# A change to a kernel

A Trainium2 kernel in raw Bass. Each change is traced through the code before it is run; then its result is given, and at the end why.

## The inputs

The reference program's inputs, by name, type and shape:

~~~text
x: float32 [8, 256, 128]
ctx_1024: float32 [8, 256, 128]
L0_attn_W_qkv: float32 [384, 128]
L0_attn_b_qkv: float32 [384]
L0_attn_W_out: float32 [128, 128]
L0_attn_b_out: float32 [128]
L0_xattn_Wq: float32 [128, 128]
L0_xattn_bq: float32 [128]
L0_xattn_Wk: float32 [128, 128]
L0_xattn_bk: float32 [128]
L0_xattn_Wv: float32 [128, 128]
L0_xattn_bv: float32 [128]
L0_ffn_scores: float32 [512, 8]
L0_ffn_expert_weights: float32 [512, 2]
L0_ffn_top_experts: int32 [512, 2]
L0_ffn_w1: float32 [128, 1024]
L0_ffn_w2: float32 [1024, 128]
L1_attn_W_qkv: float32 [384, 128]
L1_attn_b_qkv: float32 [384]
L1_xattn_Wq: float32 [128, 128]
L1_xattn_bq: float32 [128]
L1_xattn_Wk: float32 [128, 128]
L1_xattn_bk: float32 [128]
L1_xattn_Wv: float32 [128, 128]
L1_xattn_bv: float32 [128]
L1_xattn_Wo: float32 [128, 128]
L1_xattn_bo: float32 [128]
L1_ffn_routing_token: float32 [128]
L1_ffn_gamma_l: float32 [128]
L1_ffn_w1_l: float32 [64, 128]
L1_ffn_b1_l: float32 [64]
L1_ffn_w2_l: float32 [128, 64]
L1_ffn_b2_l: float32 [128]
L1_ffn_gamma_h: float32 [128]
L1_ffn_w1_h: float32 [512, 128]
L1_ffn_b1_h: float32 [512]
L1_ffn_w2_h: float32 [128, 512]
L1_ffn_b2_h: float32 [128]
~~~

## The kernel

This version passes the check below. Parts that the changes do not touch are left out, as marked.

~~~python
import concourse.bass as bass
from concourse import mybir
from contextlib import ExitStack
import numpy as np
fp32 = mybir.dt.float32
bf16 = mybir.dt.bfloat16
int32 = mybir.dt.int32
ALU = mybir.AluOpType
ACT = mybir.ActivationFunctionType
AX = mybir.AxisListType
B, S, D = 8, 256, 128
# ... lines 12 to 17 stand in the diff
L = 4
FT = 4
NF = 8
NC = 5
KEFF = 144.0
TOPK = 128
NEVER = -3e38
TOP_HALVES_AHEAD = (3, 1)
# ... lines 26 to 29 left out
LN2 = float(np.log(2.0))
# ... lines 31 to 34 left out
AHEAD_C = 3
SELF = (0, 2)
def build(nc, t):
    ctx = ExitStack()
    with ctx:
        def sb(name, shape, dt=fp32):
            return ctx.enter_context(nc.sbuf_tensor(name + "_sb", shape, dt))
        def ps(name, shape, dt=fp32):
            return ctx.enter_context(nc.psum_tensor(name, shape, dt))
        def sem(name):
            return ctx.enter_context(nc.semaphore(name))
        x_all = sb("x_all", [P, B * NT, D])
        ctxT = sb("ctxT", [P, B * S])
# ... lines 48 to 54 stand in the diff
        stats = sb("stats", [P, 2, NT, 6])
        mv = sb("mv", [P, 2, NT, 2])
        rstd = sb("rstd", [P, 2, NT])
        xn = sb("xn", [P, 2, NT, D])
        xnT = sb("xnT", [P, 2, S])
# ... lines 60 to 66 stand in the diff
        probT = sb("probT", [P, 8, NT, S])
        uT = sb("uT", [P, 2, NG, S])
        den_inv = sb("den_inv", [P, NT, H])
        o_tok = sb("o_tok", [P, 2, NT, D])
        oT = sb("oT", [P, 2, S])
        k_ctx = sb("k_ctx", [P, B * S])
        v_ctx = sb("v_ctx", [P, B, NT, D])
# ... lines 74 to 96 left out
        z_rstd = sb("z_rstd", [P, B, NT])
        s_junk = sb("s_junk", [P, D])
        rnorm = sb("rnorm", [P, B, NT])
        xr = sb("xr", [P, 2, NT, D])
        xrT = sb("xrT", [P, B * S])
        d_w1 = sb("d_w1", [P, NC, P])
        d_b1 = sb("d_b1", [P, NC])
# ... lines 104 to 113 stand in the diff
        s_row = row()
        shifted = row()
        e_row = row()
        k_inv = sb("k_inv", [B, S])
        min_junk = row()
        level = sb("level", [B, 2])
        exponent = sb("exponent", [B, 1], int32)
# ... lines 121 to 123 left out
        at_one = row()
        n_at_one = sb("n_at_one", [B, 1])
        place = row()
        highest = row()
        inv_level = sb("inv_level", [B, 1])
        score = row()
        work = [row(), row()]
# ... lines 131 to 148 stand in the diff
            sem("stats_ready"), sem("mv_ready"), sem("rstd_step"), sem("rstd_ready"), sem("xn_ready"))
# ... lines 150 to 156 stand in the diff
        s2_psum, exp_ready, pv_psum, uT_ready = sem("s2_psum"), sem("exp_ready"), sem("pv_psum"), sem("uT_ready")
        u_psum, inv_ready, o_ready = sem("u_psum"), sem("inv_ready"), sem("o_ready")
        oT_psum, oT_ready, y_psum = sem("oT_psum"), sem("oT_ready"), sem("y_psum")
        biased, x_ready = sem("biased"), sem("x_ready")
        causal_step = sem("causal_step")
        sc_psum, mask_step, negmax1_ready, bias_ready, prob_ready = (
            sem("sc_psum"), sem("mask_step"), sem("negmax1_ready"), sem("bias_ready"), sem("prob_ready"))
        probT_psum, probT_ready, o1_psum, inv1_ready, x_mid = (
            sem("probT_psum"), sem("probT_ready"), sem("o1_psum"), sem("inv1_ready"), sem("x_mid"))
        f_in, f_stats_ready, f_mv_ready, f_rstd_ready, f_xn_ready = (
            sem("f_in"), sem("f_stats_ready"), sem("f_mv_ready"), sem("f_rstd_ready"), sem("f_xn_ready"))
        f_xnT_psum, f_xnT_ready, f_h_psum, f_h_ready, f_y_psum, f_wsum_ready, f_x = (
            sem("f_xnT_psum"), sem("f_xnT_ready"), sem("f_h_psum"), sem("f_h_ready"), sem("f_y_psum"), sem("f_wsum_ready"), sem("f_x"))
        d_in, d_folded, s_tok_ready, z_stats_ready, z_mv_ready, z_ready, rn_step, rn_ready = (
            sem("d_in"), sem("d_folded"), sem("s_tok_ready"), sem("z_stats_ready"), sem("z_mv_ready"), sem("z_ready"), sem("rn_step"), sem("rn_ready"))
        xr_ready, xrT_psum, xrT_ready, light_bias = sem("xr_ready"), sem("xrT_psum"), sem("xrT_ready"), sem("light_bias")
        d_h_psum, d_h_ready, d_y_psum, light_done, heavy_copied, heavy_ready = (
            sem("d_h_psum"), sem("d_h_ready"), sem("d_y_psum"), sem("light_done"), sem("heavy_copied"), sem("heavy_ready"))
        shift_step, top_step, pick_step, score_step = sem("shift_step"), sem("top_step"), sem("pick_step"), sem("score_step")
        s_row_psum, s_row_ready, chain, shifted_ready, e_ready = (
            sem("s_row_psum"), sem("s_row_ready"), sem("chain"), sem("shifted_ready"), sem("e_ready"))
        weight_ready, w_psum, w_ready, x_final = (
            sem("weight_ready"), sem("w_psum"), sem("w_ready"), sem("x_final"))
        out_done = [sem(f"out_done{i}") for i in range(4)]
        block = ctx.enter_context(nc.Block())
        MANY = (0, B)
        def has(n, lo):
            return lo <= n < lo + B
        def prepared(i, lo):
            if lo == 0 and i + 3 < B + AHEAD:
                return i + 3
            if lo == B and lo + AHEAD_C <= i + 3 < lo + B:
                return item(i + 3)
            return None
        def v_count(n):
            return n + 1 if n < B else max(B, n + 1 - B)
        def in_middle(n):
            return B + AHEAD <= n < 3 * B + AHEAD_C
# ... lines 195 to 202 left out
            return m if m < B else m + 2 * B
        def batch(n):
            return n % B if n < 2 * B else (n + FT // NT) % B
        def tiles(n):
            return slice(NT * batch(n), NT * batch(n) + NT)
        def last_tiles(b):
            return tiles(3 * B + b)
# ... lines 210 to 215 stand in the diff
            return s1_ps[b % 2][:, 0, :].rearrange("p (t d) -> p t d", d=D)
        def light_bank(b):
            return (prep_ps, out_ps2)[b % 2][:, 0, :].rearrange("p (t d) -> p t d", d=D)
        def split(eng, m):
            n, u = m, m % 2
            eng.wait_ge(part1_ready, n + 1)
            eng.tensor_tensor(rest[:, :, :], qkf[:, u], parts[:, u, :, 0, :], ALU.subtract).then_inc(rest_ready, 1)
            eng.tensor_tensor(parts[:, u, :, 1, :], qkf[:, u], parts[:, u, :, 0, :], ALU.subtract).then_inc(rest_ready, 1)
            eng.wait_ge(rest_ready, 2 * n + 2)
            eng.tensor_tensor(parts[:, u, :, 2, :], rest[:, :, :], parts[:, u, :, 1, :], ALU.subtract).then_inc(parts_ready, 1)
            eng.wait_ge(parts_ready, n + 1)
        @block.sync
        def _(sp):
            def load_x(c):
                tiles = slice(4 * c, 4 * c + 4)
                sp.dma_start(x_all[:, tiles, :], t["x"].rearrange("b (t p) d -> p (b t) d", p=P)[:, tiles, :]).then_inc(x_in[c], 16)
            load_x(0)
            sp.dma_start(w_att[:, 0:1, :, :], t["w_att"][0:1].rearrange("l w p d -> p l w d")).then_inc(w_in, 16)
# ... lines 234 to 243 stand in the diff
            def load_ctx(part):
                half = slice(part * B * S // 2, (part + 1) * B * S // 2)
                sp.dma_start(ctxT[:, half], t["ctxT"][:, half]).then_inc(ctx_in[part], 16)
            load_ctx(0)
            def load_for_later(i):
                if i == -2:
                    load_ctx(1)
# ... lines 251 to 253 left out
                if i == 0:
                    sp.dma_start(w_att[:, 2:L, :, :], t["w_att"][2:L].rearrange("l w p d -> p l w d")).then_inc(w_rest_in, 16)
                if i == 3:
                    sp.dma_start(f_w1[:, :, :], t["f_w1"]).then_inc(f_in, 16)
                    sp.dma_start(f_ew[:, :, :], t["f_ew"]).then_inc(f_in, 16)
                if i == 4:
                    sp.dma_start(f_w2[:, :, :], t["f_w2"]).then_inc(f_in, 16)
                if i == 5:
                    for dst, name in ((d_w1[:, :, :], "d_w1"), (d_b1[:, :], "d_b1"), (gamma[:, :], "gamma")):
                        sp.dma_start(dst, t[name]).then_inc(d_in, 16)
                if i == 6:
# ... lines 265 to 296 stand in the diff
                sp.dma_start(t["out"].rearrange("b (t p) d -> p (b t) d", p=P)[:, two, :], x_all[:, two, :]).then_inc(out_done[c], 16)
            for c in range(4):
                sp.wait_ge(out_done[c], 16)
        @block.gpsimd
        def _(pool):
            pool.memset(ident[:, :], 0.0).then_inc(pool_const, 1)
            pool.memset(minus_half[:, :], -0.5).then_inc(pool_const, 1)
            pool.wait_ge(pool_const, 2)
            pool.affine_select(out=ident[:, :], in_=ident[:, :], compare_op=ALU.not_equal, fill=1.0, base=0,
                               pattern=[[-1, P]], channel_multiplier=1).then_inc(pool_const, 1)
            pool.wait_ge(pool_const, 3)
            pool.tensor_copy(ident_bf[:, :], ident[:, :]).then_inc(pool_const, 1)
            pool.memset(causal[:, :], 0.0).then_inc(causal_step, 1)
# ... lines 310 to 315 stand in the diff
                pool.tensor_scalar(rstd[:, u, :], mv[:, u, :, 1], EPS, None, ALU.add).then_inc(rstd_step, 1)
                pool.wait_ge(rstd_step, n + 1)
                pool.tensor_tensor(rstd[:, u, :], rstd[:, u, :], minus_half[:, 0:NT], ALU.pow).then_inc(rstd_ready, 1)
            def add_bias(m):
                n = item(m)
                l = n // B
                if m == 0:
# ... lines 323 to 325 left out
                pool.tensor_tensor(x2, x2, b_vo[:, l, 1:2, :].broadcast_to([P, NT, D]), ALU.add).then_inc(biased, 1)
            def v_ctx_bias(b):
                pool.wait_ge(kv_copied, 2 * b + 2)
                pool.tensor_tensor(v_ctx[:, b], v_ctx[:, b], b_vo[:, 1, 0:1, :].broadcast_to([P, NT, D]), ALU.add).then_inc(v_ctx_ready, 1)
            def z_norms(b):
# ... lines 331 to 347 left out
                pool.tensor_tensor(x2, x2, d_b2[:, 1:2, :].broadcast_to([P, NT, D]), ALU.add).then_inc(light_bias, 1)
# ... lines 349 to 353 left out
            for lo in MANY:
                if lo == B:
                    for n in range(B, 3 * B + AHEAD_C):
                        rstd_step_(n)
                        if n == B + 6:
                            f_rstd_step()
                for n in range(lo, lo + B):
# ... lines 361 to 366 stand in the diff
                        split(pool, n)
                    if lo == 0 and B // 2 > n - 3 >= 0:
                        v_ctx_bias(2 * (n - 3))
                        v_ctx_bias(2 * (n - 3) + 1)
            for b in range(3, B):
                z_norms(b)
            for b in range(B):
                pool.wait_ge(heavy_copied, b + 1)
                h2 = heavy[:, NT * b:NT * b + NT, :]
                pool.tensor_tensor(h2, h2, d_b2[:, 0:1, :].broadcast_to([P, NT, D]), ALU.add).then_inc(heavy_ready, 1)
        @block.scalar
        def _(act):
            def exps(n, h):
                c = H * n + h
                act.wait_ge(s2_psum, c + 1)
                if c >= 8:
                    act.wait_ge(pv_psum, c // G - 1)
                act.activation(probT[:, c % 8], s2_ps[c % 2][:, :, :], ACT.Exp, scale=DH ** -0.5).then_inc(exp_ready, 1)
            def xnT_copy(n):
                bank = pv_ps[0] if in_middle(n) else prep_ps
                act.wait_ge(xnT_psum, n + 1)
                if n >= 2:
                    if (n - 2) // B == 1:
                        act.wait_ge(qk_psum, n - 1)
                    else:
                        act.wait_ge(v_psum, v_count(n - 2))
                act.activation(xnT[:, n % 2, :], bank[:, 0, :], ACT.Copy).then_inc(xnT_ready, 1)
# ... lines 394 to 405 left out
            def kv_copy(b):
                act.wait_ge(kv_psum, b + 1)
                act.activation(k_ctx[:, S * b:S * b + S], s2_ps[b % 2][:, 0, :], ACT.Identity,
                               bias=b_qk[:, 1, 1:2]).then_inc(kv_copied, 1)
                act.activation(v_ctx[:, b].rearrange("p t d -> p (t d)"), s2_ps[b % 2][:, 1, :], ACT.Copy).then_inc(kv_copied, 1)
            def max_copy(n, hf):
                act.wait_ge(maxT_psum, 2 * n + hf + 1)
                if n >= 2:
                    act.wait_ge(max_in[(n - 2) % 3][hf], 16 * ((n - 2) // 3 + 1))
                act.activation(maxrow[:, n % 2, hf, :], prep_bf[0:8, 0, 0:S], ACT.Copy).then_inc(maxT_ready, 1)
# ... lines 416 to 428 stand in the diff
            def hidden(q, f):
                c = NC * q + f
                act.wait_ge(d_h_psum, c + 1)
                if q >= 2:
                    act.wait_ge(d_y_psum, 4 * (q - 1))
                act.activation(d_hT[:, q % 2, f, :], up_bank(c), ACT.Gelu, bias=d_b1[:, f:f + 1]).then_inc(d_h_ready, 1)
            def oT_copy(n):
# ... lines 436 to 438 left out
                act.activation(oT[:, n % 2, :], out_ps[:, 0:S], ACT.Copy).then_inc(oT_ready, 1)
            def softmax_exps(n):
# ... lines 441 to 444 left out
                for k in range(NT):
                    w = P if n >= 2 * B and k == 0 else S
                    act.activation(prob[:, r % 2, k, 0:w], s1_ps[r % 2][:, k, 0:w], ACT.Exp, bias=negbias[:, r % 2, k:k + 1],
                                   scale=D ** -0.5, accum_out=den[:, r % 2, k:k + 1]).then_inc(prob_ready, 1)
            def probT_copy(n):
# ... lines 450 to 454 left out
                act.activation(probT1[:, r % 2, 0:w], s2_ps[r % 2][:, :, :].rearrange("p t q -> p (t q)")[:, 0:w],
                               ACT.Copy).then_inc(probT_ready, 1)
            def f_xnT_copy():
                act.wait_ge(f_xnT_psum, 1)
                act.activation(f_xnT[:, :], prep_ps[:, :, :].rearrange("p t q -> p (t q)"), ACT.Copy).then_inc(f_xnT_ready, 1)
            def expert_gelus(first, end):
                for f in range(first, end):
                    act.wait_ge(f_h_psum, f + 1)
                    act.activation(f_hT[:, f, :], s2_ps[f % 2][:, :, :].rearrange("p t q -> p (t q)"),
                                   ACT.Gelu_apprx_tanh).then_inc(f_h_ready, 1)
            for lo in MANY:
# ... lines 466 to 494 left out
                for i in steps_of(lo):
                    x = prepared(i, lo)
                    for h in range(H):
                        if has(i, lo):
                            exps(i, h)
                        if i == 2 * B and h in UP_AT:
                            if ups == 0:
                                act.wait_ge(d_in, 96)
                                act.wait_ge(s2_psum, 2 * H * B)
                            hidden(0, ups)
                            ups += 1
                        if h == 3 and has(i, lo):
                            max_copy(i, 1)
                        if h == 4 and has(i, lo):
                            place_max(i, 1)
                        if h == 1 and has(i - 1, lo):
                            u_copy(i - 1, 1)
                        if h == 3 and x is not None:
                            xnT_copy(x)
                        if h in KV_AT.get(i, ()):
                            kv_copy(kv_done)
# ... lines 516 to 522 stand in the diff
                        if h == 12 and has(i + 1, lo):
                            place_max(i + 1, 0)
                        if h == 11 and has(i - 1, lo):
                            oT_copy(i - 1)
                        if h == 0 and lo == B and has(i - 3, lo):
                            xrT_copy(i - 3 - B)
            def shift_exp(j):
                act.wait_ge(shifted_ready, j + 1)
                act.activation(e_row[:, :], shifted[:, :], ACT.Exp).then_inc(e_ready, 1)
            def branch_copies(q):
                for b in (2 * q, 2 * q + 1):
                    act.wait_ge(d_y_psum, 2 * b + 1)
                    act.activation(heavy[:, NT * b:NT * b + NT, :], heavy_bank(b), ACT.Copy).then_inc(heavy_copied, 1)
                    act.wait_ge(d_y_psum, 2 * b + 2)
                    act.activation(x_all[:, last_tiles(b), :], light_bank(b), ACT.Copy).then_inc(light_done, 1)
            for q in range(4):
                for f in range(NC):
                    if (q, f) == SHIFT_AT:
                        shift_exp(1)
                    if q >= 1:
                        hidden(q, f)
                if q == 0:
                    xrT_copy(B - 1)
                    shift_exp(0)
                if q >= 1:
                    branch_copies(q - 1)
# ... lines 549 to 556 stand in the diff
                dve.memset(v_aug[:, slots, :, :, DH:DH + 1].rearrange("p s t h d -> p (s t h) d"), 1.0).then_inc(v_aug_ready, 1)
            prepare_v_aug(slice(0, 2), 0)
            def ln_stats(n):
                u, l = n % 2, n // B
                if l == 0 and n % 2 == 0:
                    dve.wait_ge(x_in[n // 2], 16)
                if l == 1:
# ... lines 564 to 579 left out
                    dve.wait_ge(xnT_psum, n - 1)
                for k in range(NT):
                    i = dve.tensor_scalar(xn[:, u, k, :], x_all[:, tiles(n).start + k, :], mv[:, u, k, 0:1], rstd[:, u, k:k + 1],
                                          ALU.subtract, ALU.mult)
                    if k == NT - 1:
                        i.then_inc(xn_ready, 1)
            def part1(m):
# ... lines 587 to 593 stand in the diff
            def v_copy(m):
                n = item(m)
                dve.wait_ge(v_psum, v_count(n))
                if m == 0:
                    dve.wait_ge(w_in, 48)
                if m in (0, 2):
                    dve.wait_ge(v_aug_ready, m + 2)
                if m >= 4:
                    dve.wait_ge(pv_psum, NG * (m - 3))
                bank = pv_ps[1] if in_middle(n) else prep_ps
                for k in range(NT):
                    i = dve.tensor_tensor(v_aug[:, m % 4, k, :, 0:DH], bank[:, 0, k * D:(k + 1) * D].rearrange("p (h d) -> p h d", d=DH),
                                          b_vo[:, n // B, 0, :].rearrange("p (h d) -> p h d", d=DH), ALU.add)
                    if k == NT - 1:
                        i.then_inc(v_ready, 1)
            def row_max(n, h):
                c = H * n + h
# ... lines 611 to 617 stand in the diff
                dve.wait_ge(u_psum, 2 * n + k + 1)
                if n >= 2 and k == 0:
                    dve.wait_ge(oT_psum, n - 1)
                u4 = out_ps[:, :].rearrange("p (h d) -> p h d", d=32)
                dve.reciprocal(den_inv[:, k, :], u4[:, :, DH]).then_inc(inv_ready, 1)
                dve.wait_ge(inv_ready, 2 * n + k + 1)
                dve.tensor_tensor(o_tok[:, u, k, :].rearrange("p (h d) -> p h d", d=DH), u4[:, :, 0:DH],
                                  den_inv[:, k, :].unsqueeze(2).broadcast_to([P, H, DH]), ALU.mult).then_inc(o_ready, 1)
# ... lines 626 to 630 left out
            def v_copy_one(n):
                r = n - B
                dve.wait_ge(v_psum, v_count(n))
                if r >= 2:
                    dve.wait_ge(o1_psum, r - 1)
                bank = pv_ps[1] if in_middle(n) else prep_ps
                dve.tensor_tensor(v_one[:, r % 2], bank[:, 0, :].rearrange("p (t d) -> p t d", d=D),
                                  b_vo[:, n // B, 0:1, :].broadcast_to([P, NT, D]), ALU.add).then_inc(v_ready, 1)
            def softmax_bias(n):
                r = n - B
                sc = s1_ps[r % 2]
                dve.wait_ge(sc_psum, r + 1)
                if n >= 2 * B:
# ... lines 644 to 647 left out
                    dve.tensor_reduce(negbias_raw[:, r % 2, 0:1], sc[:, 0, 0:P], axis=AX.X, op=ALU.max,
                                      negate=True).then_inc(negmax1_ready, 1)
                    dve.tensor_reduce(negbias_raw[:, r % 2, 1:2], sc[:, 1, :], axis=AX.X, op=ALU.max,
                                      negate=True).then_inc(negmax1_ready, 1)
                else:
                    dve.tensor_reduce(negbias_raw[:, r % 2, :], sc[:, :, :], axis=AX.X, op=ALU.max,
# ... lines 654 to 719 left out
            def fold_gamma():
                dve.wait_ge(d_in, 96)
                dve.tensor_scalar(d_w1[:, 0:NC - 1, :], d_w1[:, 0:NC - 1, :], gamma[:, 0:1], D ** 0.5, ALU.mult, ALU.mult).then_inc(d_folded, 1)
                dve.tensor_scalar(d_w1[:, NC - 1, :], d_w1[:, NC - 1, :], gamma[:, 1:2], D ** 0.5, ALU.mult, ALU.mult).then_inc(d_folded, 1)
                dve.memset(ones[:, :], 1.0).then_inc(s_row_ready, 1)
                dve.memset(k_inv[:, :], 1.0 / KEFF).then_inc(s_row_ready, 1)
                dve.memset(level[:, 0:1], S / KEFF * float(np.exp(LEVEL0))).then_inc(chain, 1)
            for lo in MANY:
# ... lines 728 to 756 left out
                for i in steps_of(lo):
                    x = prepared(i, lo)
                    for h in range(H):
# ... lines 760 to 762 left out
                        if has(i + 1, lo):
# ... lines 764 to 766 left out
                        if h == 3 and i == -3:
                            prepare_v_aug(slice(2, 4), 2)
                        if h == 4 and has(i - 1, lo):
                            normalise(i - 1, 0)
                        if h == 7 and has(i - 1, lo):
                            normalise(i - 1, 1)
                        if h == at(lo, 9, 8) and x is not None and has(i + 3, lo):
                            part1(i + 3)
                        if h == 14 and x is not None:
                            if has(i + 3, lo):
                                v_copy(i + 3)
                        if h == 15 and has(i - 1, lo):
                            residual(i - 1)
                        if lo == B and has(i - 2, lo):
# ... lines 781 to 787 left out
            dve.tensor_copy(s_row[:, :], pv_ps[0][0:B, 0, :]).then_inc(s_row_ready, 1)
            dve.wait_ge(s_row_ready, 3)
            dve.tensor_reduce(shift[:, :], s_row[:, :], axis=AX.X, op=ALU.max).then_inc(s_row_ready, 1)
# ... lines 791 to 807 left out
            for j, count in enumerate(BLOCKS):
# ... lines 809 to 835 left out
                dve.tensor_scalar(level[:, a:a + 1], level[:, a:a + 1], float(np.exp(LEVEL0)), None, ALU.mult).then_inc(chain, 1)
# ... lines 837 to 864 left out
            dve.tensor_copy(w_tok[:, :, :].rearrange("p t b -> p (t b)"), pv_ps[1][:, 0, 0:NT * B]).then_inc(w_ready, 1)
            dve.wait_ge(w_ready, 1)
            for b in range(B):
                for k in range(NT):
# ... lines 869 to 873 left out
                    dve.scalar_tensor_tensor(out=x1, in0=heavy[:, c, :], scalar=w_tok[:, k, b:b + 1], in1=x1,
                                             op0=ALU.mult, op1=ALU.add).then_inc(x_final, 1)
        @block.tensor
        def _(pe):
            pe.wait_ge(pool_const, 4)
            def xn_transpose(n):
                u = n % 2
                bank = pv_ps[0] if in_middle(n) else prep_ps
# ... lines 882 to 885 left out
            def qk_project(n):
# ... lines 887 to 894 left out
                pe.matmul(prep_ps[:, 1, :], w_att[:, l, 1, :], xnT[:, u, :] if l in SELF else ctxT[:, S * batch(n):S * batch(n) + S],
                          start=True, stop=True).then_inc(qk_psum, 1)
            def kv_project(b):
# ... lines 898 to 904 left out
                pe.matmul(s2_ps[b % 2][:, 0, :], w_att[:, 1, 1, :], ctxT[:, first:first + S], start=True, stop=True)
                for k in range(NT):
                    i = pe.matmul(s2_ps[b % 2][:, 1, k * D:(k + 1) * D], ctxT[:, first + k * P:first + (k + 1) * P], w_att[:, 1, 2, :],
                                  start=True, stop=True)
                i.then_inc(kv_psum, 1)
            def v_project(n):
                u, l = n % 2, n // B
                bank = pv_ps[1] if in_middle(n) else prep_ps
                for k in range(NT):
# ... lines 914 to 931 stand in the diff
                    i = pe.transpose(prep_bf[0:8, 0, k * P:(k + 1) * P], negmax[:, n % 2, k, 8 * hf:8 * hf + 8], ident_bf[:, :])
                i.then_inc(maxT_psum, 1)
            def scores(n, h):
                c, s3 = H * n + h, n % 3
                if h % 8 == 0:
# ... lines 937 to 955 stand in the diff
                if k == 0:
                    pe.wait_ge(uT_ready, 2 * n + 2)
                    if n >= 1:
                        pe.wait_ge(x_ready, n)
                else:
                    pe.wait_ge(o_ready, 2 * n + 1)
                for g in range(NG):
                    i = pe.transpose(out_ps[:, g * P:(g + 1) * P], uT[:, n % 2, g, k * P:(k + 1) * P], ident[:, :])
# ... lines 964 to 980 left out
            def up(q, chunks=range(NC)):
                for f in chunks:
                    c = NC * q + f
# ... lines 984 to 987 left out
            def scores_one(n):
# ... lines 989 to 992 left out
                for k in range(NT):
                    w = P if n >= 2 * B and k == 0 else S
                    keys = k_ctx[:, S * batch(n):S * batch(n) + S] if n < 2 * B else qkf[:, u, 1, 0:w]
                    i = pe.matmul(s1_ps[r % 2][:, k, 0:w], qkf[:, u, 0, k * P:(k + 1) * P], keys, start=True, stop=True)
                i.then_inc(sc_psum, 1)
            def prob_tiles(n):
                tiles = [(0, 0), (1, 0), (1, 1)] if n >= 2 * B else [(0, 0), (1, 0), (1, 1), (0, 1)]
                return [(q, k, c * P) for c, (q, k) in enumerate(tiles)]
            def prob_transpose(n):
# ... lines 1002 to 1005 left out
                bank = s2_ps[r % 2][:, :, :].rearrange("p t q -> p (t q)")
# ... lines 1007 to 1009 left out
            def weighted_sum_one(n):
# ... lines 1011 to 1014 left out
                else:
                    pe.wait_ge(v_ready, v_count(n))
# ... lines 1017 to 1035 left out
            def expert_up(f):
                if f >= 2:
                    pe.wait_ge(f_h_ready, f - 1)
                pe.matmul(s2_ps[f % 2][:, :, :].rearrange("p t q -> p (t q)"), f_w1[:, f, :], f_xnT[:, :],
# ... lines 1040 to 1048 left out
            for lo in MANY:
                if lo == B:
                    for i in range(B, 3 * B + 1):
                        if i == B:
                            weighted_sum(B - 1, 3)
                            pe.wait_ge(max_ready, H * B)
                        expert = i == FFN_STEP
                        if i == B + 1:
                            pe.wait_ge(uT_ready, 2 * B)
# ... lines 1058 to 1075 left out
                        for n in ahead(i, 2):
                            pe.wait_ge(xnT_ready, n)
                            if i == B:
                                pe.wait_ge(uT_ready, 2 * B - 1)
                            xn_transpose(n)
                        if i == B:
                            u_transpose(B - 1, 1)
                            pe.wait_ge(exp_ready, H * B)
# ... lines 1084 to 1090 left out
                        for n in ahead(i, 1):
                            if n >= 2 * B:
                                pe.wait_ge(v_ready, v_count(n - 1))
                                v_project(n)
                        if expert:
                            pe.wait_ge(f_h_ready, NF)
                        if B <= i < 3 * B:
                            prob_transpose(i)
                        if i == B:
# ... lines 1100 to 1105 stand in the diff
                for i in steps_of(lo):
                    x = prepared(i, lo)
                    if i == B:
                        pe.wait_ge(probT_ready, 2 * B)
                        pe.wait_ge(xnT_ready, 3 * B + AHEAD_C)
                        pe.wait_ge(v_ready, v_count(3 * B + AHEAD_C - 1))
                        pe.wait_ge(x_mid, 2 * B)
                    if x == B:
                        pe.wait_ge(w_rest_in, 16)
                    for h in range(H):
                        if (i, h) == (0, 0):
# ... lines 1117 to 1124 stand in the diff
                                pe.wait_ge(xrT_ready, 2)
                                pe.wait_ge(max_ready, 2 * H * B)
                            up(0, [ups])
                            ups += 1
                        if h == 1 and has(i - 1, lo):
                            weighted_sum(i - 1, 3)
                        if h == 3 and has(i, lo):
                            if prep_free:
# ... lines 1133 to 1135 left out
                        if h == 3 and has(i - 1, lo):
# ... lines 1137 to 1142 left out
                        if h % G == 1 and h >= G and has(i, lo):
                            weighted_sum(i, h // G - 1)
                        if h == 6 and has(i - 1, lo):
# ... lines 1146 to 1149 left out
                        if h == 11 and has(i - 1, lo):
                            o_transpose(i - 1)
                        if h == 10 and has(i + 1, lo):
# ... lines 1153 to 1159 left out
                        if h == 14 and x is not None and x // B != 1:
# ... lines 1161 to 1163 left out
                            prep_free = (v_ready, v_count(x))
                        if h == 15 and has(i - 1, lo):
                            out_project(i - 1)
                        if h == 15 and lo == B and has(i - 2, lo) and i - 2 < lo + B - 1:
# ... lines 1168 to 1172 left out
            pe.wait_ge(v_ready, v_count(4 * B - 1))
            pe.wait_ge(maxT_ready, 4 * B)
            pe.wait_ge(max_ready, 2 * H * B)
            pe.wait_ge(exp_ready, 2 * H * B)
            pe.wait_ge(uT_ready, 4 * B)
            def weight_transpose():
                pe.wait_ge(weight_ready, 1)
                for k in range(NT):
                    i = pe.transpose(pv_ps[1][:, 0, k * B:(k + 1) * B], weight[:, k * P:(k + 1) * P], ident[0:B, 0:B])
                i.then_inc(w_psum, 1)
            def down(q):
                pe.wait_ge(xrT_ready, B)
                for e in range(2):
                    b = 2 * q + e
                    pe.wait_ge(d_h_ready, NC * (q + 1))
# ... lines 1188 to 1190 left out
                    toks = [slice((NT * e + k) * P, (NT * e + k + 1) * P) for k in range(NT)]
                    for k in range(NT):
                        for f in range(NC - 1):
                            i = pe.matmul(heavy_bank(b)[:, k, :], d_hT[:, q % 2, f, toks[k]], d_w2[:, f, :],
                                          start=(f == 0), stop=(f == NC - 2))
# ... lines 1196 to 1199 left out
                    for k in range(NT):
                        pe.matmul(light_bank(b)[:, k, :], ident[:, :], x_all[:, last_tiles(b).start + k, :], start=True, stop=False)
                        i = pe.matmul(light_bank(b)[:, k, :], d_hT[:, q % 2, NC - 1, toks[k]], d_w2[:, NC - 1, :],
# ... lines 1203 to 1205 left out
            for k in range(NT):
                i = pe.transpose(pv_ps[0][0:B, 0, k * P:(k + 1) * P], s_tok[:, :, k], ident[:, :])
            i.then_inc(s_row_psum, 1)
            pe.wait_ge(xrT_ready, B - 1)
            xr_transpose(B - 1)
            for q in range(5):
                if 1 <= q < 4:
                    pe.wait_ge(xrT_ready, 2 * q + 2)
                    up(q)
                if q >= 1:
                    down(q - 1)
# ... lines 1217 to 1223 stand in the diff
    none, nob = np.zeros((D, D), np.float32), np.zeros(D, np.float32)
    w3, b3 = i["L1_attn_W_qkv"].T, i["L1_attn_b_qkv"]
    out["w_att"] = np.stack([
        np.stack([wqkv[:, 0:D][:, perm], wqkv[:, D:2 * D][:, perm], wqkv[:, 2 * D:], i["L0_attn_W_out"].T]),
        np.stack([i["L0_xattn_Wq"], i["L0_xattn_Wk"], i["L0_xattn_Wv"], none]),
        np.stack([w3[:, 0:D], w3[:, D:2 * D], w3[:, 2 * D:], none]),
        np.stack([i["L1_xattn_Wq"][:, perm], i["L1_xattn_Wk"][:, perm], i["L1_xattn_Wv"], i["L1_xattn_Wo"]])])
    out["b_qk"] = np.stack([np.stack([bqkv[0:D][perm], bqkv[D:2 * D][perm]], -1),
                            np.stack([i["L0_xattn_bq"], i["L0_xattn_bk"]], -1),
                            np.stack([b3[0:D], b3[D:2 * D]], -1),
                            np.stack([i["L1_xattn_bq"][perm], i["L1_xattn_bk"][perm]], -1)], 1)
    out["b_vo"] = np.stack([np.stack([bqkv[2 * D:], i["L0_attn_b_out"]]), np.stack([i["L0_xattn_bv"], nob]),
                            np.stack([b3[2 * D:], nob]), np.stack([i["L1_xattn_bv"], i["L1_xattn_bo"]])])
    out["f_w1"] = i["L0_ffn_w1"].reshape(D, NF, P)
    out["f_w2"] = i["L0_ffn_w2"].reshape(NF, P, D).transpose(1, 0, 2)
    out["f_ew"] = i["L0_ffn_expert_weights"].reshape(FT, P, 2).transpose(1, 0, 2)
    out["d_w1"] = np.concatenate([i["L1_ffn_w1_h"].T, pad(i["L1_ffn_w1_l"].T, 1)], 1).reshape(D, NC, P)
    out["d_w2"] = np.concatenate([i["L1_ffn_w2_h"].T, pad(i["L1_ffn_w2_l"].T, 0)], 0).reshape(NC, P, D).transpose(1, 0, 2)
    out["d_b1"] = np.concatenate([i["L1_ffn_b1_h"], pad(i["L1_ffn_b1_l"], 0)]).reshape(NC, P).T
    out["d_b2"] = np.stack([i["L1_ffn_b2_h"], i["L1_ffn_b2_l"]])
    out["gamma"] = np.stack([i["L1_ffn_gamma_h"], i["L1_ffn_gamma_l"]], -1)
    out["route"] = i["L1_ffn_routing_token"]
    return {k: np.ascontiguousarray(v) for k, v in out.items()}
def kernel(**inputs):
    import concourse.bacc as bacc
    from concourse.bass_utils import run_bass_kernel_spmd
    arrays = laid_out({k: np.asarray(v) for k, v in inputs.items()})
    nc = bacc.Bacc("TRN2", target_bir_lowering=False, num_devices=1)
    dram = {k: nc.dram_tensor(k, a.shape, mybir.dt.from_np(a.dtype), kind="ExternalInput").ap() for k, a in arrays.items()}
    dram["out"] = nc.dram_tensor("out", (B, S, D), fp32, kind="ExternalOutput").ap()
# ... lines 1254 to 1256 left out
~~~

## The check

Each version is built for the chip and then run in the instruction-level simulator with its race detector on. The run must end, and the outputs must be finite and agree with the reference within bounds. A version can fail by a data race, a semaphore race, a deadlock, NaN or inf, wrong values, a read of memory that it has not written, or a refusal by the build. The simulator fills memory that was never written with NaN and refuses most reads of bytes that still belong to an earlier tile.

## Change 1, to the kernel above

~~~diff
--- before.py
+++ after.py
@@ -12,6 +12,11 @@
 P = 128
 NT = S // P
 H, DH = 16, 8
+HP = H // 2
+ROWS = P // 2
+MAXROW = ROWS - 2
+TERMS = ((0, 0), (0, 1), (0, 2), (1, 0), (1, 1), (2, 0))
+STACKED = 16 * 2 * len(TERMS)
 G = 4
 NG = H // G
 EPS = 1e-5
@@ -48,7 +53,7 @@
         ident = sb("ident", [P, P])
         ident_bf = sb("ident_bf", [P, P], bf16)
         minus_half = sb("minus_half", [P, FT])
-        fill = sb("fill", [97, S], bf16)
+        one_rows = sb("one_rows", [2, S], bf16)
         w_att = sb("w_att", [P, L, 4, D])
         b_qk = sb("b_qk", [P, L, 2])
         b_vo = sb("b_vo", [P, L, 2, D])
@@ -60,7 +65,9 @@
         qkf = sb("qkf", [P, 2, 2, S])
         rest = sb("rest", [P, 2, S])
         parts = sb("parts", [P, 2, 2, 3, S], bf16)
-        stack = sb("stack", [P, 3, 2, H, S], bf16)
+        stack = sb("stack", [P, 3, 2, HP, S], bf16)
+        def max_rows(s3, a):
+            return stack[MAXROW::ROWS, s3, a]
         v_aug = sb("v_aug", [P, 4, NT, H, 32])
         negmax = sb("negmax", [P, 2, NT, H], bf16)
         maxrow = sb("maxrow", [DH, 2, 2, S], bf16)
@@ -104,10 +111,11 @@
         d_w2 = sb("d_w2", [P, NC, D])
         d_b2 = sb("d_b2", [P, 2, D])
         gamma = sb("gamma", [P, 2])
-        stack_free = stack[:, :, :, :, :].rearrange("p s a h n -> p (s a h n)").bitcast(fp32)
+        late = sb("late", [P, 8 * NC * P + 11 * S])
+        stack_free = late[:, :]
         d_hT = stack_free[:, 0:8 * NC * P].rearrange("p (u f q) -> p u f q", u=2, f=NC)
-        heavy = stack_free[:, 8 * NC * P:8 * NC * P + B * S].rearrange("p (t d) -> p t d", d=D)
-        rows_free = iter(range(8 * NC * P + B * S, 3 * H * S, S))
+        heavy = ctxT[:, :].rearrange("p (t d) -> p t d", d=D)
+        rows_free = iter(range(8 * NC * P, 8 * NC * P + 11 * S, S))
         def row():
             first = next(rows_free)
             return stack_free[0:B, first:first + S]
@@ -131,18 +139,17 @@
         top8 = sb("top8", [B, 8])
         weight = row()
         w_tok = sb("w_tok", [P, NT, B])
-        s1_ps = [ps(f"s1_ps{i}", [P, NT, S]) for i in range(2)]
+        s1_ps = [ps(f"s1_ps{i}", [P, NT, S]) for i in range(3)]
         s2_ps = [ps(f"s2_ps{i}", [P, NT, S]) for i in range(2)]
-        pv_ps = [ps(f"pv_ps{i}", [P, 2, S]) for i in range(2)]
+        pv_ps = [ps("pv_ps", [P, 2, S]), s1_ps[2]]
         prep_ps = ps("prep_ps", [P, 2, S])
         out_ps = ps("out_ps", [P, 512])
         prep_bf = prep_ps[:, :, :].bitcast(bf16)
-        scratch = [nc.dram_tensor(f"scratch{i}", [2, 3, DH, H, S], bf16).ap() for i in range(2)]
         x_in = [sem(f"x_in{i}") for i in range(4)]
         w_in, w_cross_in, w_rest_in = sem("w_in"), sem("w_cross_in"), sem("w_rest_in")
         ctx_in = [sem(f"ctx_in{i}") for i in range(2)]
         kv_psum, kv_copied, v_ctx_ready = sem("kv_psum"), sem("kv_copied"), sem("v_ctx_ready")
-        fill_ready = sem("fill_ready")
+        ones_ready, stack_clear = sem("ones_ready"), sem("stack_clear")
         filled = [sem(f"filled{i}") for i in range(3)]
         v_aug_ready, pool_const = sem("v_aug_ready"), sem("pool_const")
         stats_ready, mv_ready, rstd_step, rstd_ready, xn_ready = (
@@ -150,7 +157,6 @@
         xnT_psum, xnT_ready, qk_psum, qk_ready = sem("xnT_psum"), sem("xnT_ready"), sem("qk_psum"), sem("qk_ready")
         part1_ready, rest_ready, parts_ready = sem("part1_ready"), sem("rest_ready"), sem("parts_ready")
         v_psum, v_ready = sem("v_psum"), sem("v_ready")
-        scratch_in = [sem(f"scratch_in{i}") for i in range(2)]
         stacked = [sem(f"stacked{i}") for i in range(3)]
         s1_psum, max_ready, maxT_psum, maxT_ready = sem("s1_psum"), sem("max_ready"), sem("maxT_psum"), sem("maxT_ready")
         max_in = [[sem(f"max_in{i}{hf}") for hf in range(2)] for i in range(3)]
@@ -210,6 +216,8 @@
         def many(n):
             return n if n < B else n - 2 * B
         out_ps2 = out_ps[:, :].rearrange("p (t q) -> p t q", q=S)
+        def max_column(h):
+            return h // 8 * 8 + h % 2 * 4 + h // 2 % 4
         def up_bank(c):
             return (s1_ps if c < NC else s2_ps)[c % 2][:, :, :].rearrange("p t q -> p (t q)")
         def heavy_bank(b):
@@ -234,10 +242,9 @@
             sp.dma_start(b_qk[:, :, :], t["b_qk"]).then_inc(w_in, 16)
             sp.dma_start(b_vo[:, :, :, :].rearrange("p l w d -> p (l w d)"), t["b_vo"].rearrange("l w d -> (l w d)").partition_broadcast(P)).then_inc(w_in, 16)
             def fill_stack(s3):
-                sp.dma_start(stack[6 * DH:96, s3].rearrange("p a h n -> p (a h) n"),
-                             fill[6 * DH:96, :].unsqueeze(1).broadcast_to([96 - 6 * DH, 2 * H, S])).then_inc(filled[s3], 16)
-                sp.dma_start(stack[96:97, s3, 1], fill[96:97, :].unsqueeze(1).broadcast_to([1, H, S])).then_inc(filled[s3], 16)
-            sp.wait_ge(fill_ready, 2)
+                sp.wait_ge(stack_clear, s3 + 1)
+                sp.dma_start(max_rows(s3, 1), one_rows[:, :].unsqueeze(1).broadcast_to([2, HP, S])).then_inc(filled[s3], 16)
+            sp.wait_ge(ones_ready, 1)
             fill_stack(0)
             load_x(1)
             sp.dma_start(w_att[:, 1:2, :, :], t["w_att"][1:2].rearrange("l w p d -> p l w d")).then_inc(w_cross_in, 16)
@@ -265,32 +272,20 @@
                     sp.dma_start(d_w2[:, :, :], t["d_w2"]).then_inc(d_in, 16)
                     sp.dma_start(d_b2[:, :, :].rearrange("p l d -> p (l d)"), t["d_b2"].rearrange("l d -> (l d)").partition_broadcast(P)).then_inc(d_in, 16)
                     sp.dma_start(route[:, :], t["route"].partition_broadcast(P)).then_inc(d_in, 16)
-            def bounce(n):
+            def load_stack(n):
                 u, s3 = n % 2, n % 3
                 sp.wait_ge(parts_ready, n + 1)
-                if n >= 2:
-                    sp.wait_ge(stacked[(n - 2) % 3], 96 * ((n - 2) // 3 + 1))
-                sp.dma_start(scratch[u].rearrange("a j d h n -> (d h) (a j) n"),
-                             parts[:, u].rearrange("p a j n -> p (a j) n")).then_inc(scratch_in[u], 16)
-            def load_stack(n):
-                u, s3 = n % 2, n % 3
-                sp.wait_ge(scratch_in[u], 16 * (n // 2 + 1))
                 if n >= 3:
                     sp.wait_ge(s2_psum, H * (n - 2))
-                for r, m, j in ((0, 3, 0), (3, 2, 1), (5, 1, 2)):
-                    sp.dma_start(stack[DH * r:DH * (r + m), s3, 1], scratch[u][1, 0:m].rearrange("j d h n -> (j d) h n")
-                                 ).then_inc(stacked[s3], 16)
-                    sp.dma_start(stack[DH * r:DH * (r + m), s3, 0].rearrange("p h n -> p (h n)"),
-                                 scratch[u][0, j:j + 1].rearrange("j d h n -> j d (h n)").broadcast_to([m, DH, H * S])
-                                 ).then_inc(stacked[s3], 16)
+                for r, (jq, jk) in enumerate(TERMS):
+                    for a, j in ((0, jq), (1, jk)):
+                        sp.dma_start(stack[r::DH, s3, a], parts[:, u, a, j, :]).then_inc(stacked[s3], 16)
             for lo in MANY:
                 for i in range(lo - 3, lo + B):
-                    if has(i + 2, lo):
-                        load_stack(i + 2)
+                    if has(i + 3, lo):
+                        load_stack(i + 3)
                     if lo == 0:
                         load_for_later(i)
-                    if has(i + 3, lo):
-                        bounce(i + 3)
             for c in range(4):
                 sp.wait_ge(x_final, 4 * c + 4)
                 two = slice(last_tiles(2 * c).start, last_tiles(2 * c + 1).stop)
@@ -310,6 +305,9 @@
             pool.wait_ge(causal_step, 1)
             pool.affine_select(out=causal[:, :], in_=causal[:, :], compare_op=ALU.is_ge, fill=-1e30, base=0,
                                pattern=[[-1, P]], channel_multiplier=1).then_inc(causal_step, 1)
+            def clear_stack(s3):
+                pool.memset(stack[:, s3].rearrange("p a h n -> p (a h n)").bitcast(fp32), 0.0).then_inc(stack_clear, 1)
+            clear_stack(0)
             def rstd_step_(n):
                 u = n % 2
                 pool.wait_ge(mv_ready, NT * (n + 1))
@@ -361,6 +359,8 @@
                     if n < B or n >= B + AHEAD_C:
                         rstd_step_(item(n))
                     add_bias(n)
+                    if n in (0, 1):
+                        clear_stack(n + 1)
                     if lo == B and n >= lo + 5:
                         z_norms(n - lo - 5)
                     if n not in FIRST:
@@ -416,13 +416,12 @@
             def place_max(n, hf):
                 u, s3 = n % 2, n % 3
                 act.wait_ge(maxT_ready, 2 * n + hf + 1)
-                act.dma_start(stack[96:97, s3, 0, 8 * hf:8 * hf + 8, :],
-                             maxrow[:, u, hf, :]).then_inc(max_in[s3][hf], 16)
+                act.dma_start(max_rows(s3, 0)[:, HP // 2 * hf:HP // 2 * (hf + 1), :], maxrow[:, u, hf, :]).then_inc(max_in[s3][hf], 16)
             def u_copy(n, gb):
                 act.wait_ge(pv_psum, NG * n + 2 * gb + 2)
                 if n >= 2:
                     act.wait_ge(u_psum, 2 * (n - 1))
-                act.activation(uT[:, n % 2, 2 * gb:2 * gb + 2, :], pv_ps[gb][:, :, :], ACT.Copy).then_inc(uT_ready, 1)
+                act.activation(uT[:, n % 2, 2 * gb:2 * gb + 2, :], pv_ps[0][:, :, :], ACT.Copy).then_inc(uT_ready, 1)
             def xrT_copy(b):
                 act.wait_ge(xrT_psum, b + 1)
                 act.activation(xrT[:, S * b:S * b + S], prep_ps[:, 0, :], ACT.Copy).then_inc(xrT_ready, 1)
@@ -516,7 +515,7 @@
                             kv_done += 1
                         if h == 7 and x is not None:
                             qk_copy(x)
-                        if h == 13 and has(i, lo):
+                        if h == 10 and has(i, lo):
                             u_copy(i, 0)
                         if h == 11 and has(i + 1, lo):
                             max_copy(i + 1, 0)
@@ -549,8 +548,7 @@
             branch_copies(3)
         @block.vector
         def _(dve):
-            dve.memset(fill[0:96, :], 0.0).then_inc(fill_ready, 1)
-            dve.memset(fill[96:97, :], 1.0).then_inc(fill_ready, 1)
+            dve.memset(one_rows[:, :], 1.0).then_inc(ones_ready, 1)
             def prepare_v_aug(slots, count):
                 dve.memset(v_aug[:, slots].rearrange("p s t h d -> p (s t h d)"), 0.0).then_inc(v_aug_ready, 1)
                 dve.wait_ge(v_aug_ready, count + 1)
@@ -587,7 +585,7 @@
                 u = m % 2
                 dve.wait_ge(qk_ready, 2 * item(m) + 2)
                 if m >= 2:
-                    dve.wait_ge(scratch_in[u], 16 * (m // 2))
+                    dve.wait_ge(stacked[(m - 2) % 3], STACKED * ((m - 2) // 3 + 1))
                 dve.tensor_copy(parts[:, u, :, 0, :], qkf[:, u]).then_inc(part1_ready, 1)
                 if m in FIRST:
                     split(dve, m)
@@ -611,7 +609,7 @@
                 dve.wait_ge(s1_psum, c + 1)
                 if h == 0 and n >= 2:
                     dve.wait_ge(maxT_psum, 2 * (n - 1))
-                dve.tensor_reduce(negmax[:, n % 2, :, h], s1_ps[c % 2][:, :, :], axis=AX.X, op=ALU.max,
+                dve.tensor_reduce(negmax[:, n % 2, :, max_column(h)], s1_ps[c % 3][:, :, :], axis=AX.X, op=ALU.max,
                                   negate=True).then_inc(max_ready, 1)
             def normalise(n, k):
                 u = n % 2
@@ -914,18 +912,21 @@
                     src = xnT[:, u, k * P:(k + 1) * P] if l in SELF else ctxT[:, S * batch(n) + k * P:S * batch(n) + (k + 1) * P]
                     i = pe.matmul(bank[:, 0, k * D:(k + 1) * D], src, w_att[:, l, 2, :], start=True, stop=True)
                 i.then_inc(v_psum, 1)
-            def scores_for_max(n, h):
-                c, s3 = H * n + h, n % 3
-                if h == 0:
-                    pe.wait_ge(stacked[s3], 96 * (n // 3 + 1))
+            def scores_for_max(n, hp):
+                c, s3 = H * n + 2 * hp, n % 3
+                if hp == 0:
+                    pe.wait_ge(stacked[s3], STACKED * (n // 3 + 1))
                     if n < 3:
-                        pe.wait_ge(filled[s3], 32)
+                        pe.wait_ge(filled[s3], 16)
                 if c >= 2:
                     pe.wait_ge(max_ready, c - 1)
                 for k in range(NT):
-                    i = pe.matmul(s1_ps[c % 2][:, k, :], stack[0:96, s3, 0, h, k * P:(k + 1) * P], stack[0:96, s3, 1, h, :],
-                                  start=True, stop=True)
-                i.then_inc(s1_psum, 1)
+                    for p in range(2):
+                        rows = slice(ROWS * p, ROWS * p + MAXROW)
+                        i = pe.matmul(s1_ps[(c + p) % 3][:, k, :], stack[rows, s3, 0, hp, k * P:(k + 1) * P], stack[rows, s3, 1, hp, :],
+                                      start=True, stop=True)
+                        if k == NT - 1:
+                            i.then_inc(s1_psum, 1)
             def max_transpose(n, hf):
                 pe.wait_ge(max_ready, H * n + 8 * hf + 8)
                 for k in range(NT):
@@ -937,19 +938,20 @@
                     pe.wait_ge(max_in[s3][h // 8], 16 * (n // 3 + 1))
                 if c >= 2:
                     pe.wait_ge(exp_ready, c - 1)
-                for k in range(NT):
-                    i = pe.matmul(s2_ps[c % 2][:, k, :], stack[0:97, s3, 1, h, k * P:(k + 1) * P], stack[0:97, s3, 0, h, :],
+                rows = slice(ROWS * (h % 2), ROWS * (h % 2) + MAXROW + 1)
+                for k in range(NT):
+                    i = pe.matmul(s2_ps[c % 2][:, k, :], stack[rows, s3, 1, h // 2, k * P:(k + 1) * P], stack[rows, s3, 0, h // 2, :],
                                   start=True, stop=True)
                 i.then_inc(s2_psum, 1)
             def weighted_sum(n, g):
                 pe.wait_ge(exp_ready, H * n + G * (g + 1))
                 if g == 0:
                     pe.wait_ge(v_ready, v_count(item(n)))
-                if g % 2 == 0 and n >= 1:
-                    pe.wait_ge(uT_ready, 2 * (n - 1) + g // 2 + 1)
+                if g % 2 == 0 and n + g >= 1:
+                    pe.wait_ge(uT_ready, 2 * n + g // 2)
                 for k in range(NT):
                     for j in range(G):
-                        i = pe.matmul(pv_ps[g // 2][32 * j:32 * j + 32, g % 2, :], v_aug[:, n % 4, k, G * g + j, :],
+                        i = pe.matmul(pv_ps[0][32 * j:32 * j + 32, g % 2, :], v_aug[:, n % 4, k, G * g + j, :],
                                       probT[:, (G * g + j) % 8, k, :], start=(k == 0), stop=(k == NT - 1))
                 i.then_inc(pv_psum, 1)
             def u_transpose(n, k):
@@ -1100,6 +1102,7 @@
                             o_transpose(B - 1)
                             out_project(B - 1)
                     pe.wait_ge(prob_ready, NT * 2 * B)
+                    pe.wait_ge(v_ready, v_count(3 * B + AHEAD_C - 1))
                 ups = 0
                 prep_free = (qk_ready, 2 * (3 * B + AHEAD_C)) if lo else None
                 kv_done = 0 if lo == 0 else B
@@ -1117,8 +1120,8 @@
                             pe.wait_ge(kv_copied, 2 * B)
                         if has(i, lo):
                             scores(i, h)
-                        if has(i + 1, lo):
-                            scores_for_max(i + 1, h)
+                        if has(i + 1, lo) and h % 2 == 0:
+                            scores_for_max(i + 1, h // 2)
                         if i == 2 * B and h in UP_AT:
                             if ups == 0:
                                 pe.wait_ge(d_folded, 2)
@@ -1217,7 +1220,7 @@
 def laid_out(i):
     def pad(a, axis):
         return np.concatenate([a, np.zeros(a.shape[:axis] + (P - a.shape[axis],) + a.shape[axis + 1:], a.dtype)], axis)
-    perm = np.arange(D).reshape(H, DH).T.reshape(-1)
+    perm = np.arange(D).reshape(HP, 2, DH).transpose(1, 2, 0).reshape(-1)
     wqkv = i["L0_attn_W_qkv"].T
     bqkv = i["L0_attn_b_qkv"]
     out = {"x": i["x"], "ctxT": i["ctx_1024"].reshape(B * S, D).T}
~~~

### Trace

1. Hunks in diff order.
- Constants: HP=8, ROWS=64, MAXROW=62, six TERMS, STACKED=16*2*6=192.
- `fill` becomes `one_rows` [2,S].
- `stack` is halved to HP head pairs, and `max_rows` picks partitions 62 and 126.
- `late` replaces the stack alias, `heavy` moves to `ctxT`, and there are 11 rows.
- PSUM: three `s1_ps`, one own `pv_ps`, and `pv_ps[1]` is `s1_ps[2]`. The DRAM scratch and `scratch_in` go.
- Semaphores `ones_ready` and `stack_clear` are added.
- `max_column` is added.
- SP: `fill_stack` changes, `bounce` goes, `load_stack` copies from `parts`.
- Pool: `clear_stack`.
- ACT: `place_max` changes shape, `u_copy` reads `pv_ps[0]` and moves from h 13 to h 10.
- DVE: the `part1` wait, and the `row_max` column and bank.
- PE: paired `scores_for_max`, `scores` on 63 rows, `weighted_sum` waits, a new `v_ready` wait.
- Host: `perm`.

2. Layout. `perm` orders channels as (p, d, hp) with head 2hp+p, so partition = 64p+8d+hp. `stack[r::DH, s3, a]` holds 16 partitions (64p+8d+r), each 8x256, filled from 128x256 of `parts`. Flattened, (p d)(hp)(n) matches on both sides, 32768 elements each. Terms use r=0..5. Partition 62 is 6 mod 8, so no load touches the max row. The partition step sits in dim 0, as the Trainium skill's DMA page requires. The differing shapes resemble the earlier 8-row to 1x8 `place_max` copy, and the element counts agree.

3. Matmul rows. For max, rows 0:62 or 64:126 take the terms plus zero rows such as 6, 7, 14, 15. For scores, 63 rows add row 62 or 126: ones in a=1, negated max in a=0. For heads h=8hf..8hf+7, `max_column` gives 8hf+4p+(hp%4). The eight transposed rows are therefore (p, hp%4), which fill `max_rows(s3,0)[:,4hf:4hf+4]` in order. Example h=5: column 4+2=6, row 6, p=1, hp=2. Correct.

4. Who writes the zeros and ones? `clear_stack(s3)` memsets 4096 bf16 as 2048 fp32 in Pool SBUF, which is legal. `fill_stack` waits `stack_clear` s3+1 and `ones_ready` 1, and PE waits `filled` 16 for n<3. The ones are written before that.

5. Could `load_stack(1)` land before `clear_stack(1)` and be erased? The load has no wait on `stack_clear`, and the call sites of `fill_stack(1)` and `fill_stack(2)` are left out. Pool order at n=0 is `rstd_step_(0)`, `add_bias(0)`, `clear_stack(1)`, and only then `rstd_step_(1)`. The load needs `parts_ready` 2, hence qk of item 1, its normalised input, and `rstd_ready` 2 from a Pool instruction after the memset. Each Q7 core runs its share in order, so finishing the later instruction on all cores covers the memset. Slot 2 is cleared at n=1, before `rstd_step_(2)`. Slot 0 is cleared before all of these. Closed by program position.

6. Can SP hang? `fill_stack(2)` needs Pool to pass n=1, which uses x tiles 0..3 and early weights from loads issued before. `load_stack(n)` waits `s2_psum` 16(n-2). For n=3 that is item 0 finished, while PE first needs item 3 in step 2. `load_for_later(0)` follows that, and `w_rest_in` is first needed at i=5. No cycle.

7. `parts` reuse. `part1(m)` waits `stacked[(m-2)%3]` at 192*((m-2)//3+1). m=2: 192 on slot 0. m=8: slot 0 at 576, loads 0, 3, 6. m=15: slot 1 at 960, loads 1, 4, 7, 10, 13. The next load of that slot is m+1, and it needs `parts_ready` m+2, after this wait. Full totals only, so no other increments can meet it.

8. s1 banks. A pair c, c+1 uses banks c%3 and (c+1)%3, last used by c-3 and c-2. `max_ready` c-1 covers both. c=2: banks 2 and 0, wait 1, row max of 0. c=126: banks 0 and 1, wait 125. The two row tiles of one pair write different banks, so the row-tile collision of the Trainium skill's PSUM page does not arise within a pair; across pairs the `max_ready` wait orders them. In `scores`, bank c%2 always meets row tile h%2. DVE waits `s1_psum` c+1, and increments come in issue order. The pair's wait is reached by row maxima two heads back, so no cycle.

9. One `pv_ps` for four groups. g=0 waits `uT_ready` 2n, g=2 waits 2n+1. Item 0: g=2 waits 1, the copy of g 0 and 1. Item 15: 30 and 31. PE issues g=1 at h=9, ACT copies at h=10, PE needs it at h=13. With the old h=13 position the exponentials would run further first; at h=10 ACT waits for `pv_psum` 4n+2, which needs exponentials through h=7. `u_copy(n,1)` is at the next h=1, ahead of g=0 at h=5. No hang.

10. Entering the middle, `xn_transpose` writes `pv_ps[0]` after `uT_ready` 2B-1=15. Does the copy of g 2 and 3 of item 7, the sixteenth, still read that bank? The wait of 15 alone is one short. The next printed call is `u_transpose(B-1, 1)`, which waits `o_ready` 15. That needs `normalise(7,0)`, which needs `u_psum` from `u_transpose(7,0)`, so the latter must already have been issued. No line fits between the transpose loop and the k=1 call, so `u_transpose(7,0)` and its `uT_ready` 16 precede `xn_transpose`. The short wait is harmless.

11. `s1_ps[2]` as `pv_ps[1]`. On entry PE waits `max_ready` 128 before any middle v projection. On leaving, c=128 uses bank 2, and the new wait `v_ready` v_count(26)=19 covers all middle copies. Those DVE copies wait `pv_psum` at most 4*(10-3)=28, below 32. Their DVE call sites are left out. At the end, `weight_transpose` follows `max_ready` 256, and `s_row` transposes into `pv_ps[0]` follow `uT_ready` 32. PSUM sum: 3+2+1+1+1=8 banks.

12. Aliases. `heavy` in `ctxT` is written after `d_y_psum`, from PE instructions behind all ctxT projections. `late` is 5120+2816 fp32. Rows printed: s_row, shifted, e_row, min_junk, at_one, place, highest, score, two work, weight = 11, exactly 11 slots; lines 121 to 123 are unseen. SBUF changes by -24576+31744=+7168 bytes; the full total cannot be formed.

13. Forecast. No printed line yields a fault. The riskiest new access is `xn_transpose` into the now shared `pv_ps[0]`, closed by `pe.wait_ge(uT_ready, 2 * n + 2)` in `u_transpose(B-1, 0)`. Next is the memset against `load_stack(1)`, closed by Pool order before `rstd_step_(1)`. Remaining doubt lies in the space total and unseen lines. A pass is expected.

Verdict before the run: it passes the check (chance of passing: 80 in 100).

### Result

The version passed the check. It also gave the right result on a Trainium2 chip.

## Why change 1 passed

A near version failed with a data race:

~~~text
PsumBankConflict: PSUM bank conflict (core 0): DVE READ(s1_ps2) and the earlier PE WRITE(s1_ps2) both use PSUM bank 2, partitions 0-31, and nothing orders them: the earlier instruction is PE instruction #1249 and engine DVE is only synchronized with PE instructions through #1246.
Prior Instruction I-5950 :  PE Matmult out=[dt.float32@s1_ps2_set+256:[[512, 128], [1, 256]]] in=[dt.bfloat16@stack_sb_set+10240:[[12288, 62], [1, 256]], dt.bfloat16@stack_sb_set+8320:[[12288, 62], [1, 128]]] start_tensor_calc=True stop_tensor_calc=True tile_size=(64, 128) tile_position=(0, 0)  update:S[s1_psum]++1
[cut]
~~~

From that version to this one:

~~~diff
--- before.py
+++ after.py
@@ -1103,4 +1103,5 @@
                             out_project(B - 1)
                     pe.wait_ge(prob_ready, NT * 2 * B)
+                    pe.wait_ge(v_ready, v_count(3 * B + AHEAD_C - 1))
                 ups = 0
                 prep_free = (qk_ready, 2 * (3 * B + AHEAD_C)) if lo else None
~~~

The easiest place to break is the bank that `pv_ps = [ps("pv_ps", [P, 2, S]), s1_ps[2]]` now shares. In the middle, `v_project` writes it and DVE copies it out; after the middle, `scores_for_max` writes it.

Item 8 starts at c=128, and 128 % 3 = 2. Its wait `max_ready` 127 was already met on entry to the middle, by `H * B` = 128. The same `v_ready` wait at `if i == B` comes too late, because item 8's maxima are issued at i=7. Only the new `pe.wait_ge(v_ready, v_count(3 * B + AHEAD_C - 1))`, 19, holds PE until item 26's copy is done.

The near version lacks just that line. Its matmul reads `stack_sb_set+10240` and `+8320`: slot 2, pair 0, k=1, row tile (0, 0). Items 2, 5, 8, 11 and 14 all fit those offsets; the place of the missing wait picks item 8, so c=128. In issue order k=0 p=0, k=0 p=1, k=1 p=0, it is the third matmul of the pair, which fits #1249 against #1246 if nothing stands between. The message does not name the DVE instruction's call; it is likely the `v_copy` of item 26.

The deciding rule, that two engines on one bank and quadrant must be ordered, is in the message and in the Trainium skill's PSUM page, which makes it a hardware error. The near version on a chip: not run.

The trace in hindsight. The forecast was right. Step 11 decided it: bank 2 at c=128, and the `v_ready` wait of 19, which is 8 copies for items 0 to 7 plus 11 for items 16 to 26. Step 13 ranked `xn_transpose` into `pv_ps[0]` as riskiest; the near run shows the danger at the other shared bank, which step 11 had closed with the right line. Step 5 rested on no earlier `rstd_step_` call in left-out lines, step 6 on unseen `fill_stack` calls, step 11 on unseen `v_copy` call sites, and step 12 on an unformed SBUF total and unseen rows. The result settles space and the row count; the simulator run found no race in the rest, and the chip gave the right result.

To carry over. When a PSUM bank is given a second name and two phases use it, check at each phase change that the new writer waits for the last reader under the other name. A wait on its own phase's counter may already be met, and a correct wait one step later may be too late for work issued ahead.
